# A change to a kernel

A Trainium2 kernel in raw Bass. Each change is traced through the code before it is run; then its result is given, and at the end why.

## The kernel

This version passes the check below. Parts that the changes do not touch are left out, as marked.

~~~python
from contextlib import ExitStack, contextmanager
import concourse.bass as bass
from concourse import mybir
ALU = mybir.AluOpType
ACT = mybir.ActivationFunctionType
AX = mybir.AxisListType
F32 = mybir.dt.float32
F32R = mybir.dt.float32r
P = 128
BANK = 512
class Count:
    def __init__(self, seq, per_seq, credit=0):
        self.base, self.per_seq, self.n = seq * per_seq + credit, per_seq, 0
    def next(self, k=1):
        self.n += k
        return self.base + self.n
    def now(self):
        return self.base + self.n
    def ago(self, k):
        return self.base + (self.n - k)
@contextmanager
def looped(i, times, per_turn):
    before = [(c, c.base, c.n) for c in per_turn]
    for c, k in per_turn.items():
        c.base = c.base + i * k
    yield
    for c, base, n in before:
        assert c.n - n == per_turn[c], (c.n - n, per_turn[c])
        c.base, c.n = base, n + per_turn[c] * times
def macaron_block(nc, x, w_gu, w_dn, w_router, w_qk, w_v, w_out, b_out, expert_rows, key_blocks, out):
    D = x.shape[1]
    KC = D // P
    SEQS = 2
    TOK = x.shape[0] // SEQS
    TT = TOK // P
    HALVES = TOK // BANK
    TPH = TT // HALVES
    NE = w_router.shape[2]
    PAIRS = w_dn.shape[0]
    TILES = 2 * PAIRS
    HEADS, DH = 16, 32
    HG = P // DH
    GROUPS = HEADS // HG
    STACK = 3 * DH
    SCALE = float(DH) ** -0.5
    EPS = 1e-5
    LOOP_PAIRS = (PAIRS - 3) // 2
    assert TILES * P == expert_rows.shape[1] and PAIRS == 3 + 2 * LOOP_PAIRS and HALVES == 2
    A_UNITS = HG * (TT * HALVES + HALVES)
    MOE_AUX = TT + 1 + HALVES + TILES * HALVES
    FINISH = GROUPS * HALVES * (1 + TT)
    ATT_AUX = GROUPS * (2 * HALVES + A_UNITS + HALVES) + FINISH
    AUX = 2 * MOE_AUX + TT + ATT_AUX
    GU = 2 * TILES * HALVES
    DN = 2 * PAIRS * TT + TT
    ST = GROUPS * HALVES * TT * 2
    STEPS = GROUPS * HALVES * TT
    STEP_LINKS = 3 * (7 + TT) + 2 * 9 + GROUPS * 2 * HALVES + HEADS * 2 + GROUPS * HALVES * 3
    assert AUX % 2 == 0 and DN % 2 == 0
    with ExitStack() as ctx:
        def sb(where, name, shape, dt=F32):
            return where.enter_context(nc.sbuf_tensor(name, shape, dt))
        def sem(name):
            return ctx.enter_context(nc.semaphore(name))
# ... lines 65 to 79 left out
        with ExitStack() as moe:
# ... lines 81 to 86 left out
            gu_raw = sb(moe, "gu_raw", [P, 2, 2 * KC * P])
            gu_hi = sb(moe, "gu_hi", [P, 2, 2 * KC * P], F32R)
            gu_lo = sb(moe, "gu_lo", [P, 2, 2 * KC * P], F32R)
            h_sb = sb(moe, "h_sb", [P, 2, D])
            sb(moe, "unused", [P, 1024])
            act_hi = sb(moe, "act_hi", [P, 4, TOK], F32R)
            act_lo = sb(moe, "act_lo", [P, 4, TOK], F32R)
            sel_all = sb(moe, "sel_all", [2 * NE, TILES, P])
            logits_lo = sb(moe, "logits_lo", [P, TT, NE])
            logits = sb(moe, "logits", [P, TT, NE])
            top = sb(moe, "top", [P, TT, 1])
            shifted = sb(moe, "shifted", [P, TT, NE])
            expd = sb(moe, "expd", [P, TT, NE])
            beats = sb(moe, "beats", [P, NE, TT, NE])
            rank = sb(moe, "rank", [P, TT, NE])
            picked = sb(moe, "picked", [P, TT, NE])
            total = sb(moe, "total", [P, TT, 1])
            inv_total = sb(moe, "inv_total", [P, TT, 1])
            combine = sb(moe, "combine", [P, TT, NE])
            combine_s = sb(moe, "combine_s", [P, TT, 2 * NE], F32R)
            combineT = sb(moe, "combineT", [2 * NE, TOK], F32R)
            sel = sb(moe, "sel", [2 * NE, 2, P], F32R)
        with ExitStack() as att:
            qst, kst = [], []
            for slot in range(2):
                qst.append(sb(att, f"qst{slot}", [P, HG, TOK], F32R))
                kst.append(sb(att, f"kst{slot}", [P, HG, TOK], F32R))
            probsT = sb(att, "probsT", [P, 2, HG, BANK])
            block_out = sb(att, "block_out", [P, TT, BANK])
            v_sb = sb(att, "v_sb", [P, TT, D])
            qkT_hi = sb(att, "qkT_hi", [P, 2, BANK], F32R)
            qkT_lo = sb(att, "qkT_lo", [P, 2, BANK], F32R)
            qk_hi = sb(att, "qk_hi", [P, 2, KC, P], F32R)
            with ExitStack() as under_lo:
                qk_raw = sb(under_lo, "qk_raw", [P, 2, KC, P])
            qk_lo = sb(att, "qk_lo", [P, 2, KC, P], F32R)
            first_out = sb(att, "first_out", [P, HALVES, BANK])
# ... lines 124 to 134 left out
        gu_ps = ctx.enter_context(nc.psum_tensor("gu_ps", [P, 4, BANK], F32))
        aux_ps = ctx.enter_context(nc.psum_tensor("aux_ps", [P, 2, BANK], F32))
        dn_ps = ctx.enter_context(nc.psum_tensor("dn_ps", [P, 2, BANK], F32))
        x_in, x_out, const_in, bias_in = sem("x_in"), sem("x_out"), sem("const_in"), sem("bias_in")
        gu_in = [sem("gu_in0"), sem("gu_in1")]
        dn_in, sel_in, attn_w_in, qk_w_in = sem("dn_in"), sem("sel_in"), sem("attn_w_in"), sem("qk_w_in")
        stack_in = [sem(f"stack_in{k}") for k in range(2 * HALVES)]
        head_in = [sem(f"head_in{h}") for h in range(HG)]
# ... lines 143 to 147 left out
        attn_w_hi, qk_w_hi = sem("attn_w_hi"), sem("qk_w_hi")
# ... lines 149 to 152 left out
        out_copied = sem("out_copied")
# ... lines 154 to 156 left out
        aux_drained = sem("aux_drained")
# ... lines 158 to 160 left out
        attn_w_lo, qk_w_lo = sem("attn_w_lo"), sem("qk_w_lo")
        dn_drained = sem("dn_drained")
        below_ready, max_ready = sem("below_ready"), sem("max_ready")
        sums_drained = sem("sums_drained")
        w_ready, outT_ready = sem("w_ready"), sem("outT_ready")
        aux_full, gate_full, up_full, dn_full = sem("aux_full"), sem("gate_full"), sem("up_full"), sem("dn_full")
        scores_full, out_full, v_full = sem("scores_full"), sem("out_full"), sem("v_full")
        probs_used = sem("probs_used")
        x_rows = x.rearrange("(s t p) d -> s p t d", s=SEQS, p=P)
        out_rows = out.rearrange("(s t p) d -> s p t d", s=SEQS, p=P)
        V_AHEAD = 2
        PROJ = [(0, 0), (1, 0), (0, 1), (1, 1)]
        PROJ_STEP = {(0, 0): TT - 1, (1, 0): TT + TPH - 1, (0, 1): 2 * TT - 1, (1, 1): 2 * TT - 1}
        FIRST_STEP = 3
        def queue_bank(k):
            if MOE_AUX + TT <= k < MOE_AUX + TT + ATT_AUX:
                return gu_ps[:, 2 + k % 4, :] if k % 4 < 2 else aux_ps[:, k % 4 - 2, :]
            return aux_ps[:, k % 2, :]
        A_GAP = 4
        def a_units():
            units = []
            for h in range(HG):
                for k in range(TT * HALVES):
                    if h and k == A_GAP:
                        units += [("row", h - 1, n) for n in range(HALVES)]
                    units.append(("scores", h, k // HALVES, k % HALVES))
            return units + [("row", HG - 1, n) for n in range(HALVES)]
# ... lines 188 to 204 left out
        def last_units():
            half = GROUPS * HALVES - 1
            return [("sum", half)] + [("block", half, j) for j in range(TT)]
        def first_units():
            units = [("v", t) for t in range(TPH)] + [("proj", 0, part, n) for part, n in PROJ]
            units += [("v", t) for t in range(TPH, TPH + V_AHEAD)]
            rest = [("v", t) for t in range(TPH + V_AHEAD, TT)] + [("proj", 1, part, n) for part, n in PROJ]
            maxima = [("A", 0, u) for u in a_units()]
            for k, u in enumerate(rest):
                units += maxima[len(maxima) * k // len(rest):len(maxima) * (k + 1) // len(rest)]
                units.append(u)
            return units
        def all_units():
            order = [u for u in first_units() if u[0] != "v"]
            for st, places in enumerate(attention_steps()):
                for u in sum(places, []):
                    order.append(("A", st // (HALVES * TT) + 1, u) if u[0] in ("scores", "row") else u)
            return order + last_units()
        NUMBER = {u: k for k, u in enumerate(all_units())}
        assert len(NUMBER) == ATT_AUX
        UNIT_DMAS = 16 * 3 * HG
        STACKED = GROUPS - 1
        HEAD_DMAS = 16 * 3 * 2 * HALVES
        block = ctx.enter_context(nc.Block())
        @block.sync
        def _(sp):
            sp.sem_inc(x_out, 16)
            sp.dma_start(router_raw[:], w_router).then_inc(const_in, 16)
            sp.dma_start(key_rows[STACK:STACK + 2 * TT, :], key_blocks).then_inc(const_in, 16)
            with sp.Fori(0, SEQS) as seq:
                hi_c, lo_c = Count(seq, 2 * TILES), Count(seq, 2 * TILES)
                dhi_c, dlo_c = Count(seq, 2 * PAIRS), Count(seq, 2 * PAIRS)
                drained_c = Count(seq, AUX, 2)
                scores_c = Count(seq, ST)
                dn_c = Count(seq, DN, 2)
                def load_moe():
                    sp.dma_start(sel_all[:].rearrange("e j r -> e (j r)"), expert_rows).then_inc(sel_in, 16)
                    with sp.Fori(0, PAIRS) as i:
                        with looped(i, PAIRS, {hi_c: 2, lo_c: 2, dhi_c: 1, dlo_c: 1}):
                            for s in range(2):
                                sp.wait_ge(gu_hi_done, hi_c.next())
                                sp.wait_ge(gu_lo_done, lo_c.next())
                                sp.dma_start(gu_raw[:, s, :], w_gu[i * 2 + s]).then_inc(gu_in[s], 16)
                            sp.wait_ge(dn_hi_done, dhi_c.next())
                            sp.wait_ge(dn_lo_done, dlo_c.next())
                            sp.dma_start(dn_raw[:].rearrange("p a d -> p (a d)"), w_dn[i]).then_inc(dn_in, 16)
                sp.wait_ge(x_out, seq * 16 + 16)
                sp.dma_start(x_sb[:], x_rows[seq]).then_inc(x_in, 16)
                load_moe()
                sp.wait_ge(gu_hi_done, hi_c.now() + 2)
                sp.wait_ge(gu_lo_done, lo_c.now() + 2)
                sp.dma_start(gu_raw[:].rearrange("p a d -> p (a d)"), w_v).then_inc(attn_w_in, 16)
                before_units = drained_c.next(MOE_AUX + TT)
                for g in range(GROUPS):
                    if g == 0:
                        sp.wait_ge(aux_drained, before_units)
                        sp.dma_start(first_out[:, 0, :], b_out.partition_broadcast(P)).then_inc(bias_in, 16)
                    else:
                        sp.wait_ge(aux_drained, before_units + (NUMBER[("proj", g - 1) + PROJ[-1]] + 1))
                    sp.dma_start(qk_raw[:].rearrange("p a c f -> p (a c f)"), w_qk[g]).then_inc(qk_w_in, 16)
                    if g == 1:
                        for h in range(HG):
                            for k, (part, n) in enumerate(PROJ):
                                for r in range(3):
                                    sp.dma_start((kst if part else qst)[0][r * DH:(r + 1) * DH, h, n * BANK:(n + 1) * BANK].bitcast(F32),
                                                 block_out[h * DH:(h + 1) * DH, 2 * k + (r == 2 - part), :]).then_inc(head_in[h], 16)
                    for k, (part, n) in enumerate(PROJ if g else []):
                        sp.wait_ge(aux_drained, before_units + (NUMBER[("proj", g, part, n)] + 1))
                        for r in range(3):
                            src = qkT_lo if r == 2 - part else qkT_hi
                            for h in range(HG):
                                sp.dma_start((kst if part else qst)[g % 2][r * DH:(r + 1) * DH, h, n * BANK:(n + 1) * BANK].bitcast(F32),
                                             src[h * DH:(h + 1) * DH, k % 2, :].bitcast(F32)).then_inc(stack_in[k], 16)
                scores_c.next(ST)
                sp.wait_ge(scores_full, scores_c.now())
                sp.dma_start(gu_raw[:].rearrange("p a d -> p (a d)"), w_out).then_inc(attn_w_in, 16)
                dn_c.next(PAIRS * TT + TT)
                sp.wait_ge(dn_drained, dn_c.now())
                load_moe()
                dn_c.next(PAIRS * TT)
                sp.wait_ge(dn_drained, dn_c.now())
                sp.dma_start(out_rows[seq], x_sb[:]).then_inc(x_out, 16)
            sp.wait_ge(x_out, 16 * (SEQS + 1))
        @block.gpsimd
        def _(pool):
            nc.gpsimd.memset(ident[:], 0.0).then_inc(ident_zero, 1)
            nc.gpsimd.memset(one_col[:], 0.0).then_inc(ident_zero, 1)
            pool.wait_ge(ident_zero, 2)
            nc.gpsimd.memset(one_col[:, DH - 1:DH], 1.0).then_inc(consts_done, 1)
            nc.gpsimd.affine_select(out=ident[:], in_=ident[:], compare_op=ALU.not_equal, fill=1.0, base=0,
                                    pattern=[[-1, P]], channel_multiplier=1).then_inc(consts_done, 1)
            with pool.Fori(0, SEQS) as seq:
                drained_c = Count(seq, AUX, 2)
                drained_c.next(MOE_AUX + TT)
                pool.wait_ge(bias_in, seq * 16 + 16)
                pool.wait_ge(aux_drained, drained_c.now())
                for t in range(TT):
                    nc.gpsimd.tensor_tensor(x_sb[:, t, :], x_sb[:, t, :], first_out[:, 0, :], ALU.add).then_inc(bias_added, 1)
                first = drained_c.now()
                for half in range(GROUPS * HALVES):
                    for j in range(1, TT):
                        pool.wait_ge(aux_drained, first + (NUMBER[("block", half, j)] + 1))
                        if half or j > 1:
                            pool.wait_ge(terms_added, seq * (GROUPS * HALVES * (TT - 1)) + (half * (TT - 1) + j - 1))
                        nc.gpsimd.tensor_tensor(acc[:], acc[:], term[:, j % 2, :], ALU.add).then_inc(terms_added, 1)
        @block.scalar
        def _(act):
# ... lines 312 to 318 left out
            with act.Fori(0, SEQS) as seq:
# ... lines 320 to 330 left out
                def layer_norm():
                    act.wait_ge(var_ready, var_c.next())
                    nc.scalar.activation(ln[:, 1, :], ln[:, 0, :], ACT.Sqrt).then_inc(std_ready, 1)
                    act.wait_ge(ln_ready, ln_c.next())
                    for t in range(TT):
                        if t >= 2:
                            act.wait_ge(aux_full, full_c.next())
                        nc.scalar.activation(h_sb[:, t % 2, :], x_sb[:, t, :], ACT.Identity,
                                             scale=ln[:, 4, t:t + 1], bias=ln[:, 5, t:t + 1]).then_inc(h_ready, 1)
                    full_c.next(2)
                def split_gu(s, j):
                    act.wait_ge(gu_in[s], gin_c[s].next() * 16)
                    nc.scalar.activation(sel[:, s, :], sel_all[:, bass.ds(j, 1), :], ACT.Copy)
                    nc.scalar.activation(gu_hi[:, s, :], gu_raw[:, s, :], ACT.Copy).then_inc(gu_hi_done, 1)
# ... lines 345 to 359 left out
                def moe(split_v):
                    act.wait_ge(sel_in, sel_c.next() * 16)
                    split_gu(0, 0)
                    split_gu(1, 1)
                    layer_norm()
                    act.wait_ge(shifted_ready, shifted_c.next())
                    nc.scalar.activation(expd[:], shifted[:], ACT.Exp).then_inc(exp_ready, 1)
                    pair(0, True, first=True)
                    pair(1, True, first=True)
                    per = {gin_c[0]: 2, gin_c[1]: 2, din_c: 2, gate_c: 4 * HALVES, up_c: 4 * HALVES,
                           freed_c: 4 * HALVES, dn_c: 2 * TT}
                    with act.Fori(0, LOOP_PAIRS) as i:
                        with looped(i, LOOP_PAIRS, per):
                            for k in range(2):
                                dn_c.next(TT)
                                pair(i * 2 + 2 + k, True, s0=2 * k)
                    dn_c.next(TT)
                    pair(PAIRS - 1, False)
                    act.wait_ge(up_full, up_c.now())
                    if split_v:
                        act.wait_ge(attn_w_in, seq * 32 + 16)
                        nc.scalar.activation(gu_hi[:], gu_raw[:], ACT.Copy).then_inc(attn_w_hi, 1)
                    dn_c.next(2 * TT)
# ... lines 383 to 386 left out
                def ones_for_max(slot):
                    for h in range(HG):
                        nc.scalar.activation(kst[slot][STACK:STACK + 2 * TT, h, :].rearrange("r (j k) -> r j k", k=P),
                                             key_rows[STACK:STACK + 2 * TT, :].unsqueeze(2).to_broadcast([2 * TT, TT, P]),
                                             ACT.Copy).then_inc(ones_in_stack, 1)
                def split_qk(g):
                    act.wait_ge(qk_w_in, qin_c.next() * 16)
                    nc.scalar.activation(qk_hi[:], qk_raw[:], ACT.Copy).then_inc(qk_w_hi, 1)
                split_qk(0)
                act.wait_ge(aux_drained, drained_c.now())
                ones_for_max(0)
                nc.scalar.activation(beta[:].rearrange("p t h d -> p (t h d)"), hT_hi[:].rearrange("p c t -> p (c t)")[:, 0:TT * P],
                                     ACT.Copy, scale=0.0).then_inc(beta_zero, 1)
                act.wait_ge(beta_zero, seq + 1)
                def blocks_beta(h):
                    act.wait_ge(below_ready, below_c.next())
                    nc.scalar.activation(beta[:, :, h, 0:TT], below_max[:], ACT.Exp, scale=SCALE).then_inc(beta_ready, 1)
                def copy_block(step):
                    half, j = divmod(step, TT)
                    act.wait_ge(out_full, out_c.next())
                    if half:
                        act.wait_ge(aux_drained, drained_c.base + (drained_c.n + NUMBER[("block", half - 1, j)] + 1))
                    nc.scalar.activation(block_out[:, j, :], dn_ps[:, 0, :], ACT.Copy).then_inc(out_copied, 1)
                for u in first_units():
                    if u[0] == "v":
                        act.wait_ge(v_full, seq * TT + (u[1] + 1))
                        nc.scalar.activation(v_sb[:, u[1], :], gu_ps[:, u[1] % 2, :], ACT.Copy).then_inc(v_drained, 1)
                    if u == ("v", TT - 1):
                        ones_for_max(1)
# ... lines 416 to 419 left out
                for step, places in enumerate(attention_steps()):
                    if step < STEPS:
                        for pr in range(2):
                            act.wait_ge(scores_full, scores_c.next())
                            if pr == 0:
                                act.wait_ge(probs_used, used_c.next())
                            nc.scalar.activation(probsT[:, step % 2, 2 * pr:2 * pr + 2, :],
                                                 gu_ps[:, 0:2, :], ACT.Exp, scale=SCALE).then_inc(probs_ready, 1)
# ... lines 428 to 431 left out
                    for u in sum(places, []):
                        if u[0] == "row" and u[2] == 0:
                            blocks_beta(u[1])
                    g = step // (HALVES * TT)
                    if step == g * HALVES * TT and g + 2 < GROUPS:
                        split_qk(g + 2)
                act.wait_ge(attn_w_in, seq * 32 + 32)
                nc.scalar.activation(gu_hi[:], gu_raw[:], ACT.Copy).then_inc(attn_w_hi, 1)
                dn_c.next(TT)
                full_c.n = AUX - MOE_AUX
                moe(False)
                assert dn_c.n == DN and gate_c.n == GU and used_c.n == STEPS
        @block.vector
        def _(dve):
# ... lines 446 to 456 left out
            ins.then_inc(router_ready, 1)
            v.tensor_reduce(in_head[:], ident[:].rearrange("p (h d) -> p h d", d=DH), AX.X, ALU.add).then_inc(router_ready, 1)
            dve.wait_ge(router_ready, 2)
            v.tensor_copy(head_rows[:].rearrange("p (h d) -> p h d", d=DH),
                          in_head[:].to_broadcast([P, HG, DH])).then_inc(router_ready, 1)
            dve.wait_ge(const_in, 32)
            v.tensor_copy(router[:, :, 0:NE], router_raw[:]).then_inc(router_ready, 1)
            dve.wait_ge(router_ready, 4)
            v.tensor_tensor(router[:, :, NE:2 * NE], router_raw[:], router[:, :, 0:NE].bitcast(F32),
                            ALU.subtract).then_inc(router_ready, 1)
            with dve.Fori(0, SEQS) as seq:
                step_c = Count(seq, STEP_LINKS)
# ... lines 469 to 475 left out
                def link(ins):
                    ins.then_inc(dve_step, 1)
                    dve.wait_ge(dve_step, step_c.next())
                def aux_unit():
                    bank = queue_bank(full_c.n)
                    dve.wait_ge(aux_full, full_c.next())
                    drained_c.next()
                    return bank
# ... lines 484 to 537 left out
                def split_gu(s):
                    dve.wait_ge(gu_hi_done, ghi_c.next())
                    v.tensor_tensor(gu_lo[:, s, :], gu_raw[:, s, :], gu_hi[:, s, :].bitcast(F32),
                                    ALU.subtract).then_inc(gu_lo_done, 1)
                def evacuate(s0, split_next):
# ... lines 543 to 545 left out
                    for s in range(2):
                        for n in range(HALVES):
# ... lines 548 to 558 left out
                            v.tensor_tensor(act_lo[:, s0 + s, cols], acts[:, n, :],
                                            act_hi[:, s0 + s, cols].bitcast(F32), ALU.subtract).then_inc(act_ready, 1)
                        if split_next:
                            split_gu(s)
                def add_down():
                    for t in range(TT):
                        at = dn_c.n % 2
                        dve.wait_ge(dn_full, dn_c.next())
                        v.scalar_tensor_tensor(out=x_sb[:, t, :], in0=dn_ps[:, at, :], scalar=0.5, in1=x_sb[:, t, :],
                                               op0=ALU.mult, op1=ALU.add).then_inc(dn_drained, 1)
                def moe(split_v):
                    layer_norm()
                    split_gu(0)
                    split_gu(1)
                    route()
                    evacuate(0, True)
                    evacuate(2, True)
                    add_down()
                    per = {full_c: 4 * HALVES, drained_c: 4 * HALVES, silu_c: 4 * HALVES, up_c: 4 * HALVES,
                           acts_c: 4 * HALVES, act_hi_c: 4 * HALVES, ghi_c: 4, dhi_c: 2, dn_c: 2 * TT}
                    with dve.Fori(0, LOOP_PAIRS) as i:
                        with looped(i, LOOP_PAIRS, per):
                            evacuate(0, True)
                            add_down()
                            evacuate(2, True)
                            add_down()
                    evacuate(0, False)
                    add_down()
                    if split_v:
                        dve.wait_ge(attn_w_hi, seq * 2 + 1)
                        v.tensor_tensor(gu_lo[:], gu_raw[:], gu_hi[:].bitcast(F32), ALU.subtract).then_inc(attn_w_lo, 1)
                    add_down()
                    dve.wait_ge(dn_drained, dn_c.now() + 2)
                dve.wait_ge(x_in, seq * 16 + 16)
                moe(True)
                layer_norm()
                def split_qk():
                    dve.wait_ge(qk_w_hi, qhi_c.next())
                    v.tensor_tensor(qk_lo[:], qk_raw[:], qk_hi[:].bitcast(F32), ALU.subtract).then_inc(qk_w_lo, 1)
                split_qk()
                def proj_unit(g, part, n):
                    k = PROJ.index((part, n))
                    if g:
                        hi, lo = qkT_hi[:, k % 2, :], qkT_lo[:, k % 2, :]
                    else:
                        hi, lo = block_out[:, 2 * k, :].bitcast(F32R), block_out[:, 2 * k + 1, :]
                    if g > 1 or g and k >= 2:
                        before, quarter = divmod((g - 1) * 2 * HALVES + k - 2, 2 * HALVES)
                        dve.wait_ge(stack_in[quarter], seq * (STACKED * UNIT_DMAS) + (before + 1) * UNIT_DMAS)
                    ps = aux_unit()
                    link(v.tensor_copy(hi, ps))
                    v.tensor_tensor(lo, ps, hi.bitcast(F32), ALU.subtract).then_inc(aux_drained, 1)
                def a_unit(g, u):
                    if u[0] == "scores":
                        _, h, qt, kh = u
                        ps = aux_unit().rearrange("p (j k) -> p j k", k=P)
                        v.tensor_reduce(block_max[:, qt, kh * TPH:(kh + 1) * TPH], ps, AX.X, ALU.max).then_inc(aux_drained, 1)
                        if (qt, kh) == (TT - 1, HALVES - 1):
                            dve.wait_ge(aux_drained, drained_c.now())
                            v.tensor_scalar(neg_max[:], block_max[:], -1.0, None, ALU.mult)
                            link(v.tensor_reduce(full_max[:], block_max[:], AX.X, ALU.max))
                            if g or h:
                                dve.wait_ge(beta_ready, seq * HEADS + (g * HG + h))
                            v.tensor_tensor(below_max[:], block_max[:], full_max[:].to_broadcast([P, TT, TT]),
                                            ALU.subtract).then_inc(below_ready, 1)
                            link(v.tensor_copy(neg_max_s[:, :, :, 0], neg_max[:]))
                            v.tensor_tensor(neg_max_s[:, :, :, 1], neg_max[:], neg_max_s[:, :, :, 0].bitcast(F32),
                                            ALU.subtract).then_inc(max_ready, 1)
                    else:
                        _, h, n = u
# ... lines 629 to 631 left out
                def weights(half):
                    n = half % HALVES
                    dve.wait_ge(probs_used, seq * STEPS + (2 + (half + 1) * TT))
                    if half:
                        dve.wait_ge(terms_added, seq * (GROUPS * HALVES * (TT - 1)) + (half * (TT - 1) - 1))
                    v.tensor_tensor(term[:, 0, :], dn_ps[:, 1, :], betaT[:, n * BANK:(n + 1) * BANK],
                                    ALU.mult).then_inc(sums_drained, 1)
                    dve.wait_ge(sums_drained, seq * (GROUPS * HALVES) + (half + 2))
                    link(v.tensor_copy(w_hi[:], term[:, 0, :]))
                    v.tensor_tensor(w_lo[:], term[:, 0, :], w_hi[:].bitcast(F32), ALU.subtract).then_inc(w_ready, 1)
                def finish_unit(u):
                    if u[0] == "sum":
                        ps = aux_unit()
                        v.reciprocal(inv_sum[:], ps).then_inc(aux_drained, 1)
                        return
                    _, half, j = u
                    ps = aux_unit()
                    if j >= 3:
                        dve.wait_ge(terms_added, seq * (GROUPS * HALVES * (TT - 1)) + (half * (TT - 1) + j - 2))
                    if j == 0 and half > HALVES:
                        dve.wait_ge(outT_ready, seq * (GROUPS * HALVES) + half)
                    dve.wait_ge(out_copied, seq * STEPS + (half * TT + j + 2))
                    out = term[:, j % 2, :] if j else acc[:]
                    v.tensor_tensor(out, block_out[:, j, :], ps, ALU.mult).then_inc(aux_drained, 1)
                def split_out(src, half):
                    g, n = divmod(half, HALVES)
                    cols = slice(n * BANK, (n + 1) * BANK)
                    link(v.tensor_copy(hT_hi[:, g, cols], src))
                    v.tensor_tensor(hT_lo[:, g, cols], src, hT_hi[:, g, cols].bitcast(F32),
                                    ALU.subtract).then_inc(outT_ready, 1)
                def finish(half):
                    dve.wait_ge(terms_added, seq * (GROUPS * HALVES * (TT - 1)) + (half + 1) * (TT - 1))
                    if half == 0:
                        dve.wait_ge(bias_added, (seq + 1) * TT)
                    if half < HALVES:
                        link(v.tensor_tensor(first_out[:, half, :], acc[:], inv_sum[:], ALU.mult))
                        return
                    if half == HALVES:
                        for k in range(HALVES):
                            split_out(first_out[:, k, :], k)
                    link(v.tensor_tensor(acc[:], acc[:], inv_sum[:], ALU.mult))
                    split_out(acc[:], half)
# ... lines 674 to 678 left out
                    elif u[0] == "A":
                        a_unit(0, u[2])
                for step, places in enumerate(attention_steps()):
                    g = step // (HALVES * TT)
                    if step == g * HALVES * TT + 1 and g + 2 < GROUPS:
                        split_qk()
                    if step % TT == 1 and step > 2 * TT:
                        finish(step // TT - 2)
                    for place in range(3):
                        for u in places[place]:
                            if u[0] in ("scores", "row"):
                                a_unit(g + 1, u)
                            elif u[0] == "proj":
                                proj_unit(*u[1:])
                            elif u[0] == "beta":
                                v.tensor_copy(betaT[:, u[2] * BANK:(u[2] + 1) * BANK], aux_unit()).then_inc(aux_drained, 1)
                            else:
                                finish_unit(u)
                        if place == 1 and step and step % TT == 0:
                            weights(step // TT - 1)
                finish(GROUPS * HALVES - 2)
                for u in last_units():
                    finish_unit(u)
                finish(GROUPS * HALVES - 1)
                dve.wait_ge(attn_w_hi, seq * 2 + 2)
                v.tensor_tensor(gu_lo[:], gu_raw[:], gu_hi[:].bitcast(F32), ALU.subtract).then_inc(attn_w_lo, 1)
                dve.wait_ge(bias_added, (seq + 1) * TT)
                for t in range(TT):
                    at = dn_c.n % 2
                    dve.wait_ge(dn_full, dn_c.next())
                    v.tensor_tensor(x_sb[:, t, :], dn_ps[:, at, :], x_sb[:, t, :], ALU.add).then_inc(dn_drained, 1)
                dve.wait_ge(dn_drained, dn_c.now() + 2)
                moe(False)
                assert step_c.n == STEP_LINKS, step_c.n
                assert full_c.n == AUX and dn_c.n == DN and up_c.n == GU
        @block.tensor
        def _(pe):
            def product(ps, lhs, rhs, last=None):
                parts = [(c, a, b) for a, b in ((0, 0), (0, 1), (1, 0)) for c in range(KC)]
                for n, (c, a, b) in enumerate(parts):
                    mm = pe.matmul(ps, lhs(c, a), rhs(c, b), start=n == 0, stop=n == len(parts) - 1)
                return mm
# ... lines 721 to 723 left out
            with pe.Fori(0, SEQS) as seq:
# ... lines 725 to 735 left out
                def aux_bank():
                    k = aux_c.n
                    aux_c.next()
                    pe.wait_ge(aux_drained, aux_c.ago(2) if MOE_AUX + TT <= k < MOE_AUX + TT + ATT_AUX else aux_c.now())
                    return queue_bank(k)
                def drained(unit):
                    pe.wait_ge(aux_drained, aux_c.base + (unit + 1 + 2))
                def hT(lo, c, cols):
                    return (hT_lo if lo else hT_hi)[:, c, cols]
                def layer_norm():
                    for t in range(TT):
                        pe.wait_ge(h_ready, h_c.next())
                        ps = aux_bank()
                        for c in range(KC):
                            mm = pe.transpose(ps[:, c * P:(c + 1) * P], h_sb[:, t % 2, c * P:(c + 1) * P], ident[:])
                        mm.then_inc(aux_full, 1)
                def unit(s, n, before_combine=None):
                    sl, cols = s % 2, slice(n * BANK, (n + 1) * BANK)
                    def w(part):
                        return lambda c, lo: (gu_lo if lo else gu_hi)[:, sl, (part * KC + c) * P:(part * KC + c + 1) * P]
                    pe.wait_ge(silu_ready, gate_c.next())
                    product(gu_ps[:, n, :], w(0), lambda c, lo: hT(lo, c, cols)).then_inc(gate_full, 1)
                    if before_combine:
                        before_combine()
                    ps = aux_bank()
                    pe.matmul(ps, sel[:, sl, :], combineT[:, cols], start=True, stop=True).then_inc(aux_full, 1)
                    pe.wait_ge(acts_done, up_c.next())
                    product(gu_ps[:, 2 + n, :], w(1), lambda c, lo: hT(lo, c, cols)).then_inc(up_full, 1)
                def gate_up(s0, before_combine=None):
                    for s in range(2):
                        pe.wait_ge(gu_hi_done, ghi_c.next())
                        pe.wait_ge(gu_lo_done, glo_c.next())
                        for n in range(HALVES):
                            unit(s, n, before_combine if (s, n) == (0, 0) else None)
# ... lines 770 to 782 left out
                def moe():
                    first = aux_c.n
                    layer_norm()
                    ps = aux_bank()
                    for t in range(TT):
                        drained(first + t)
                        cols = slice(t * P, (t + 1) * P)
                        lg = ps[:, t * 2 * NE:(t + 1) * 2 * NE]
                        for c in range(KC):
                            pe.matmul(lg, hT_hi[:, c, cols], router[:, c, :], start=c == 0, stop=False)
                        for c in range(KC):
                            mm = pe.matmul(lg[:, 0:NE], hT_lo[:, c, cols], router[:, c, 0:NE], start=False, stop=c == KC - 1)
                    mm.then_inc(aux_full, 1)
                    gate_up(0, before_combine=combine_rows)
                    gate_up(2)
                    down(0)
                    per = {aux_c: 4 * HALVES, gate_c: 4 * HALVES, up_c: 4 * HALVES, ghi_c: 4, glo_c: 4,
                           dhi_c: 2, dlo_c: 2, act_c: 4 * HALVES, dn_c: 2 * TT}
                    with pe.Fori(0, LOOP_PAIRS) as i:
                        with looped(i, LOOP_PAIRS, per):
                            gate_up(0)
                            down(2)
                            gate_up(2)
                            down(0)
                    gate_up(0)
                    down(2)
                    down(0)
                def combine_rows():
                    pe.wait_ge(combine_ready, cw_c.next())
                    for n in range(HALVES):
                        ps = aux_bank()
                        for q in range(TPH):
                            mm = pe.transpose(ps[0:2 * NE, q * P:(q + 1) * P],
                                              combine_s[:, n * TPH + q, :].bitcast(F32), ident[:])
                        mm.then_inc(aux_full, 1)
                    drained(aux_c.n - 1)
# ... lines 819 to 823 left out
                def w512(c, lo):
                    w = (gu_lo if lo else gu_hi)[:].rearrange("p a (b d) -> p (a b) d", d=D)
                    return w[:, c, :]
                pe.wait_ge(silu_ready, gate_c.now() + 2)
                def v_tile(t):
                    pe.wait_ge(v_drained, seq * TT + (t + 1))
                    product(gu_ps[:, t % 2, :], lambda c, lo: hT(lo, c, slice(t * P, (t + 1) * P)), w512).then_inc(v_full, 1)
                def proj_unit(g, part, n):
                    if (part, n) == PROJ[0]:
                        pe.wait_ge(qk_w_hi, qhi_c.next())
                        pe.wait_ge(qk_w_lo, qlo_c.next())
                    ps = aux_bank()
                    product(ps, lambda c, lo: (qk_lo if lo else qk_hi)[:, part, c, :],
                            lambda c, lo: hT(lo, c, slice(n * BANK, (n + 1) * BANK))).then_inc(aux_full, 1)
# ... lines 838 to 857 left out
                def beta_unit(g, n):
                    if n == 0:
                        pe.wait_ge(beta_ready, seq * HEADS + (g + 1) * HG)
                    ps = aux_bank()
                    for c in range(TPH):
                        mm = pe.transpose(ps[:, c * P:(c + 1) * P],
                                          beta[:, n * TPH + c, :, :].rearrange("p h d -> p (h d)"), ident[:])
                    mm.then_inc(aux_full, 1)
                def finish_unit(u):
                    if u[0] == "sum":
                        pe.wait_ge(w_ready, seq * (GROUPS * HALVES) + (u[1] + 1))
                        lhs = head_rows[:]
                    else:
                        lhs = block_rows[:, u[2], :]
                    ps = aux_bank()
                    pe.matmul(ps, lhs, w_hi[:], start=True, stop=False)
                    pe.matmul(ps, lhs, w_lo[:], start=False, stop=True).then_inc(aux_full, 1)
                def probs_v(step):
                    half, kt = divmod(step, TT)
                    g = half // HALVES
                    probs_c.next(2)
                    pe.wait_ge(probs_ready, probs_c.now())
                    pe.wait_ge(out_copied, seq * STEPS + (step + 1))
                    for h in range(HG):
                        mm = pe.matmul(dn_ps[h * DH:(h + 1) * DH, 0, :], v_sb[:, kt, g * P + h * DH:g * P + (h + 1) * DH],
                                       probsT[:, step % 2, h, :], start=True, stop=True, tile_position=(0, h * DH))
                    mm.then_inc(out_full, 1)
                def row_sums(step):
                    half, kt = divmod(step, TT)
                    if kt == 0:
                        pe.wait_ge(sums_drained, seq * (GROUPS * HALVES) + (half + 1))
                    for h in range(HG):
                        mm = pe.matmul(dn_ps[h * DH:(h + 1) * DH, 1, :], one_col[:, DH - 1 - kt:2 * DH - 1 - kt],
                                       probsT[:, step % 2, h, :], start=kt == 0, stop=kt == TT - 1,
                                       tile_position=(0, h * DH))
                    mm.then_inc(probs_used, 1)
                before_units = aux_c.n
                for u in first_units():
# ... lines 896 to 902 left out
                for step, places in enumerate(attention_steps()):
# ... lines 904 to 909 left out
                    for place in range(3):
                        if place < 2 and step < STEPS:
                            pe.wait_ge(probs_ready, scores_c.next())
                            for h in (2 * place, 2 * place + 1):
                                mm = pe.matmul(gu_ps[:, h % 2, :], kst[g % 2][0:STACK + 2 * TT, h, kt * P:(kt + 1) * P],
                                               qst[g % 2][0:STACK + 2 * TT, h, n * BANK:(n + 1) * BANK], start=True, stop=True)
                            mm.then_inc(scores_full, 1)
                        if place == 2 and step:
                            row_sums(step - 1)
# ... lines 919 to 925 left out
                            else:
                                finish_unit(u)
                        if place == 0 and step:
                            probs_v(step - 1)
                for u in last_units():
                    finish_unit(u)
                drained(aux_c.n - 1)
                pe.wait_ge(attn_w_hi, seq * 2 + 2)
                pe.wait_ge(attn_w_lo, seq * 2 + 2)
                pe.wait_ge(outT_ready, (seq + 1) * (GROUPS * HALVES))
                for t in range(TT):
                    at = dn_c.n % 2
                    pe.wait_ge(dn_drained, dn_c.next())
                    product(dn_ps[:, at, :], lambda c, lo: hT(lo, c, slice(t * P, (t + 1) * P)), w512).then_inc(dn_full, 1)
                moe()
                assert aux_c.n == AUX and dn_c.n == DN and up_c.n == GU
    return nc
def kernel(L0_attn_x, L0_attn_w_qkv, L0_attn_w_out, L0_attn_b_out, L0_ffn_gate_up_proj, L0_ffn_down_proj,
           L0_ffn_router_w):
    import numpy as np
    import concourse.bacc as bacc
    from concourse.bass_utils import run_bass_kernel_spmd
    def own(a):
        return np.ascontiguousarray(a)
    shape = L0_attn_x.shape
    D = shape[-1]
    KC = D // P
    E, H2, _ = L0_ffn_gate_up_proj.shape
    H = H2 // 2
    TILES = E * H // P
# ... lines 956 to 966 left out
    expert_rows = np.tile(np.equal(np.arange(E)[:, None], rows[None, :]), (2, 1)).astype(np.float32)
# ... lines 968 to 973 left out
    args = [nc.dram_tensor(n, a.shape, F32, kind="ExternalInput").ap() for n, a in arrays.items()]
    out = nc.dram_tensor("out", arrays["x"].shape, F32, kind="ExternalOutput").ap()
# ... lines 976 to 979 left out
~~~

## The check

Each version is built for the chip and then run in the instruction-level simulator with its race detector on. The run must end, and the outputs must be finite and agree with the reference within bounds. A version can fail by a data race, a semaphore race, a deadlock, NaN or inf, wrong values, a read of memory that it has not written, or a refusal by the build. The simulator fills memory that was never written with NaN and refuses most reads of bytes that still belong to an earlier tile.

## Change 1, to the kernel above

~~~diff
--- before.py
+++ after.py
@@ -92,6 +92,7 @@
             act_hi = sb(moe, "act_hi", [P, 4, TOK], F32R)
             act_lo = sb(moe, "act_lo", [P, 4, TOK], F32R)
             sel_all = sb(moe, "sel_all", [2 * NE, TILES, P])
+            sel = sb(moe, "sel", [2 * NE, 2, P], F32R)
             logits_lo = sb(moe, "logits_lo", [P, TT, NE])
             logits = sb(moe, "logits", [P, TT, NE])
             top = sb(moe, "top", [P, TT, 1])
@@ -105,7 +106,6 @@
             combine = sb(moe, "combine", [P, TT, NE])
             combine_s = sb(moe, "combine_s", [P, TT, 2 * NE], F32R)
             combineT = sb(moe, "combineT", [2 * NE, TOK], F32R)
-            sel = sb(moe, "sel", [2 * NE, 2, P], F32R)
         with ExitStack() as att:
             qst, kst = [], []
             for slot in range(2):
@@ -114,6 +114,11 @@
             probsT = sb(att, "probsT", [P, 2, HG, BANK])
             block_out = sb(att, "block_out", [P, TT, BANK])
             v_sb = sb(att, "v_sb", [P, TT, D])
+            with ExitStack() as under_qk:
+                wo_hi = sb(under_qk, "wo_hi", [P, KC, D], F32R)
+                with ExitStack() as under_lo:
+                    wo_raw = sb(under_lo, "wo_raw", [P, KC, D])
+                wo_lo = sb(under_qk, "wo_lo", [P, KC, D], F32R)
             qkT_hi = sb(att, "qkT_hi", [P, 2, BANK], F32R)
             qkT_lo = sb(att, "qkT_lo", [P, 2, BANK], F32R)
             qk_hi = sb(att, "qk_hi", [P, 2, KC, P], F32R)
@@ -168,6 +173,7 @@
         probs_used = sem("probs_used")
         x_rows = x.rearrange("(s t p) d -> s p t d", s=SEQS, p=P)
         out_rows = out.rearrange("(s t p) d -> s p t d", s=SEQS, p=P)
+        WO_STEP = (GROUPS - 1) * HALVES * TT + 1
         V_AHEAD = 2
         PROJ = [(0, 0), (1, 0), (0, 1), (1, 1)]
         PROJ_STEP = {(0, 0): TT - 1, (1, 0): TT + TPH - 1, (0, 1): 2 * TT - 1, (1, 1): 2 * TT - 1}
@@ -224,7 +230,9 @@
         assert len(NUMBER) == ATT_AUX
         UNIT_DMAS = 16 * 3 * HG
         STACKED = GROUPS - 1
-        HEAD_DMAS = 16 * 3 * 2 * HALVES
+        HEAD_DMAS = 16 * 3 * 2
+        def first_slot(part, lo, n):
+            return (part * 2 + lo) * HALVES + n
         block = ctx.enter_context(nc.Block())
         @block.sync
         def _(sp):
@@ -235,10 +243,10 @@
                 hi_c, lo_c = Count(seq, 2 * TILES), Count(seq, 2 * TILES)
                 dhi_c, dlo_c = Count(seq, 2 * PAIRS), Count(seq, 2 * PAIRS)
                 drained_c = Count(seq, AUX, 2)
-                scores_c = Count(seq, ST)
                 dn_c = Count(seq, DN, 2)
+                def load_sel():
+                    sp.dma_start(sel_all[:].rearrange("e j r -> e (j r)"), expert_rows).then_inc(sel_in, 16)
                 def load_moe():
-                    sp.dma_start(sel_all[:].rearrange("e j r -> e (j r)"), expert_rows).then_inc(sel_in, 16)
                     with sp.Fori(0, PAIRS) as i:
                         with looped(i, PAIRS, {hi_c: 2, lo_c: 2, dhi_c: 1, dlo_c: 1}):
                             for s in range(2):
@@ -250,6 +258,7 @@
                             sp.dma_start(dn_raw[:].rearrange("p a d -> p (a d)"), w_dn[i]).then_inc(dn_in, 16)
                 sp.wait_ge(x_out, seq * 16 + 16)
                 sp.dma_start(x_sb[:], x_rows[seq]).then_inc(x_in, 16)
+                load_sel()
                 load_moe()
                 sp.wait_ge(gu_hi_done, hi_c.now() + 2)
                 sp.wait_ge(gu_lo_done, lo_c.now() + 2)
@@ -264,10 +273,12 @@
                     sp.dma_start(qk_raw[:].rearrange("p a c f -> p (a c f)"), w_qk[g]).then_inc(qk_w_in, 16)
                     if g == 1:
                         for h in range(HG):
-                            for k, (part, n) in enumerate(PROJ):
+                            for part in range(2):
                                 for r in range(3):
-                                    sp.dma_start((kst if part else qst)[0][r * DH:(r + 1) * DH, h, n * BANK:(n + 1) * BANK].bitcast(F32),
-                                                 block_out[h * DH:(h + 1) * DH, 2 * k + (r == 2 - part), :]).then_inc(head_in[h], 16)
+                                    at = first_slot(part, r == 2 - part, 0)
+                                    sp.dma_start((kst if part else qst)[0][r * DH:(r + 1) * DH, h, :].bitcast(F32),
+                                                 block_out[h * DH:(h + 1) * DH, at:at + HALVES, :].rearrange("p a b -> p (a b)")
+                                                 ).then_inc(head_in[h], 16)
                     for k, (part, n) in enumerate(PROJ if g else []):
                         sp.wait_ge(aux_drained, before_units + (NUMBER[("proj", g, part, n)] + 1))
                         for r in range(3):
@@ -275,12 +286,11 @@
                             for h in range(HG):
                                 sp.dma_start((kst if part else qst)[g % 2][r * DH:(r + 1) * DH, h, n * BANK:(n + 1) * BANK].bitcast(F32),
                                              src[h * DH:(h + 1) * DH, k % 2, :].bitcast(F32)).then_inc(stack_in[k], 16)
-                scores_c.next(ST)
-                sp.wait_ge(scores_full, scores_c.now())
-                sp.dma_start(gu_raw[:].rearrange("p a d -> p (a d)"), w_out).then_inc(attn_w_in, 16)
+                sp.dma_start(wo_raw[:].rearrange("p c d -> p (c d)"), w_out).then_inc(attn_w_in, 16)
+                sp.wait_ge(probs_used, seq * STEPS + (2 + STEPS))
+                load_sel()
+                load_moe()
                 dn_c.next(PAIRS * TT + TT)
-                sp.wait_ge(dn_drained, dn_c.now())
-                load_moe()
                 dn_c.next(PAIRS * TT)
                 sp.wait_ge(dn_drained, dn_c.now())
                 sp.dma_start(out_rows[seq], x_sb[:]).then_inc(x_out, 16)
@@ -435,8 +445,11 @@
                     g = step // (HALVES * TT)
                     if step == g * HALVES * TT and g + 2 < GROUPS:
                         split_qk(g + 2)
-                act.wait_ge(attn_w_in, seq * 32 + 32)
-                nc.scalar.activation(gu_hi[:], gu_raw[:], ACT.Copy).then_inc(attn_w_hi, 1)
+                    if step == WO_STEP:
+                        act.wait_ge(attn_w_in, seq * 32 + 32)
+                        for quarter in stack_in:
+                            act.wait_ge(quarter, (seq + 1) * (STACKED * UNIT_DMAS))
+                        nc.scalar.activation(wo_hi[:], wo_raw[:], ACT.Copy).then_inc(attn_w_hi, 1)
                 dn_c.next(TT)
                 full_c.n = AUX - MOE_AUX
                 moe(False)
@@ -601,7 +614,7 @@
                     if g:
                         hi, lo = qkT_hi[:, k % 2, :], qkT_lo[:, k % 2, :]
                     else:
-                        hi, lo = block_out[:, 2 * k, :].bitcast(F32R), block_out[:, 2 * k + 1, :]
+                        hi, lo = block_out[:, first_slot(part, 0, n), :].bitcast(F32R), block_out[:, first_slot(part, 1, n), :]
                     if g > 1 or g and k >= 2:
                         before, quarter = divmod((g - 1) * 2 * HALVES + k - 2, 2 * HALVES)
                         dve.wait_ge(stack_in[quarter], seq * (STACKED * UNIT_DMAS) + (before + 1) * UNIT_DMAS)
@@ -682,6 +695,9 @@
                     g = step // (HALVES * TT)
                     if step == g * HALVES * TT + 1 and g + 2 < GROUPS:
                         split_qk()
+                    if step == WO_STEP + 1:
+                        dve.wait_ge(attn_w_hi, seq * 2 + 2)
+                        v.tensor_tensor(wo_lo[:], wo_raw[:], wo_hi[:].bitcast(F32), ALU.subtract).then_inc(attn_w_lo, 1)
                     if step % TT == 1 and step > 2 * TT:
                         finish(step // TT - 2)
                     for place in range(3):
@@ -699,11 +715,10 @@
                 finish(GROUPS * HALVES - 2)
                 for u in last_units():
                     finish_unit(u)
-                finish(GROUPS * HALVES - 1)
-                dve.wait_ge(attn_w_hi, seq * 2 + 2)
-                v.tensor_tensor(gu_lo[:], gu_raw[:], gu_hi[:].bitcast(F32), ALU.subtract).then_inc(attn_w_lo, 1)
                 dve.wait_ge(bias_added, (seq + 1) * TT)
                 for t in range(TT):
+                    if t == 2:
+                        finish(GROUPS * HALVES - 1)
                     at = dn_c.n % 2
                     dve.wait_ge(dn_full, dn_c.next())
                     v.tensor_tensor(x_sb[:, t, :], dn_ps[:, at, :], x_sb[:, t, :], ALU.add).then_inc(dn_drained, 1)
@@ -929,14 +944,17 @@
                             probs_v(step - 1)
                 for u in last_units():
                     finish_unit(u)
-                drained(aux_c.n - 1)
+                pe.wait_ge(out_copied, (seq + 1) * STEPS + 1)
                 pe.wait_ge(attn_w_hi, seq * 2 + 2)
                 pe.wait_ge(attn_w_lo, seq * 2 + 2)
-                pe.wait_ge(outT_ready, (seq + 1) * (GROUPS * HALVES))
                 for t in range(TT):
+                    if t % TPH == 0:
+                        pe.wait_ge(outT_ready, seq * (GROUPS * HALVES) + (GROUPS * HALVES - 1 + t // TPH))
                     at = dn_c.n % 2
                     pe.wait_ge(dn_drained, dn_c.next())
-                    product(dn_ps[:, at, :], lambda c, lo: hT(lo, c, slice(t * P, (t + 1) * P)), w512).then_inc(dn_full, 1)
+                    product(dn_ps[:, at, :], lambda c, lo: hT(lo, c, slice(t * P, (t + 1) * P)),
+                            lambda c, lo: (wo_lo if lo else wo_hi)[:, c, :]).then_inc(dn_full, 1)
+                drained(aux_c.n - 1)
                 moe()
                 assert aux_c.n == AUX and dn_c.n == DN and up_c.n == GU
     return nc
~~~

### Trace

1. The hunks, in order.
   - `sel` moves to directly after `sel_all`.
   - `wo_hi`, `wo_raw`, `wo_lo` are declared after `v_sb` and released before `qkT_hi`.
   - `WO_STEP` is added.
   - `HEAD_DMAS` becomes 96, and `first_slot` indexes `block_out`.
   - SP: `scores_c` goes and `load_sel` is split from `load_moe`. Head DMAs are merged, `w_out` goes to `wo_raw`, and the second MoE load waits on `probs_used`.
   - ACT splits `wo_hi` at `WO_STEP`, with waits on `attn_w_in` and `stack_in`.
   - DVE: `proj_unit` uses `first_slot`, `wo_lo` is made at `WO_STEP + 1`, and the last `finish` moves to `t == 2`.
   - PE: new waits precede the output projection, its operands are `wo_*`, and `drained` moves after it.

2. Sizes. KC=4 and D=512 follow from `gu_raw` holding a D-wide weight matrix and `hT_hi[:, g, ...]` with GROUPS=4. HALVES=2 gives TOK=1024, TT=8, TPH=4, STEPS=64. In `att`, qst/kst take 0–64 KiB, `probsT` 64–80, `block_out` 80–96, `v_sb` 96–112. `wo_hi` is 8 KiB at 112–120, and `wo_raw` and `wo_lo` share 120–128. Below them `qkT_hi` is 112–116, `qkT_lo` 116–120, `qk_hi` 120–124, `qk_raw`/`qk_lo` 124–128. The `wo` group therefore fits exactly over the four qk buffers, and the peak does not grow.

3. Does the `w_out` DMA overwrite `qk_hi`/`qk_lo` under a reader? SP's last waits are `aux_drained >= before_units + NUMBER[("proj", 3, part, n)] + 1` for all four quarters. DVE gives these after consuming the PE products that read those weights. The only later `qk_raw` DMA is in the next sequence. Closed.

4. Does `wo_hi` overwrite `qkT_hi`/`qkT_lo` while stack DMAs read them? Each `stack_in[k]` gets 3·4 DMAs of 16, or 192, for each of g=1,2,3: 576 per sequence. ACT waits `(seq + 1) * (STACKED * UNIT_DMAS)`, 576 then 1152, the full count. The Trainium skill's DMA page says only the full increment means all data landed, which is what is awaited here.

5. `wo_lo` over `wo_raw`: `wo_raw` is read elementwise at the address written, with two tensor inputs. The Trainium skill's VectorE page gives `tensor_tensor` no 2-port mode, so no second port runs ahead. DVE waits `attn_w_hi >= seq*2+2`. ACT has finished reading `wo_raw` by then. The values 1 and 2 per sequence are the w_v and w_out splits, and PE waits both splits at `seq*2+2`. `attn_w_in` at 32 per sequence is two DMAs, the second issued long after the first was consumed.

6. Can step 49 deadlock? `WO_STEP` = 3·16+1 = 49. Projection 3 must precede the group 3 maxima, which run in the group 2 steps, so SP has passed its loop by step 48. SP's `w_out` issue needs nothing from ACT at step 49. DVE's wait sits at step 50, behind ACT's step 49. No cycle.

7. Head DMAs. `first_slot` gives part 0: hi 0,1, lo 2,3; part 1: hi 4,5, lo 6,7. For q (part 0) lo is r==2; for k it is r==1, as before. The source `[32, 2, 512]` flattens to 1024, matching `[r*DH:(r+1)*DH, h, :]`. Each `head_in[h]` gets 2·3·16=96, equal to `HEAD_DMAS`. SP waits for the last group-0 projection first, so all eight slots are written. The `head_in` waits themselves are left out.

8. Does the early second `load_sel`/`load_moe` hit live attention data? `probs_used >= seq*64 + 66` matches the credit of 2 in `weights`. In PE's loop `probs_v(63)` and `row_sums(63)` follow all scores; the skill states that matmuls complete in order, so qst, kst, `probsT` and `v_sb` are dead. Still live are, among others, `block_out`, `wo_*`, `betaT`, `w_hi`, `w_lo`, `term` and `acc`. `gu_raw` and `dn_raw` precede `act_hi`; the base of `gu_raw` depends on left-out lines 81–86.

9. Constraints on that base, X. `ones_for_max(0)` writes `kst[0]` while `gu_hi` still serves the v tiles, and group-0 maxima use slot 0 there too. `ones_for_max(1)` comes after the last v tile. This makes it likely that the 24 KiB of gu buffers lie in slot 1, 32–64, so that X lies in 32–40. `sel_all` starts at X+64, that is then 96 or later, after `block_out`. With X=32 the `unused` 4 KiB makes `act_hi` 64–80 and `act_lo` 80–96, an exact alignment. `sel_all` is TILES/2 KiB and `sel` 1 KiB, so both lie in dead `v_sb` for TILES up to 30. This explains the move of `sel`, though the exact TILES is not printed.

10. ACT can now run `split_gu(0,0)` and `split_gu(1,1)` during the output projection. They write `sel` and `gu_hi` after `sel_in` and `gu_in`, both behind `probs_used`. PE no longer reads `gu_hi` for the output, so removing the `dn_drained` wait loses no reader there. `layer_norm` on ACT waits `var_ready`, which DVE produces after the projection is added; later writes to `h_sb`, logits and the tiles over `wo_*` follow that.

11. PE's removed `drained`. The output product writes `dn_ps` banks 0 and 1. Bank 0: `out_copied >= (seq+1)*64+1` covers copy 63, since step s gives s+2 with the credit. Bank 1: DVE `weights(7)` reads it before `w_ready`, which PE awaited in the last `sum` unit. No bank conflict. `drained` still precedes `moe()`.

12. `outT_ready`: for t=0..3 PE waits 7, for t=4..7 it waits 8, per sequence. Finish(2) issues halves 0,1,2, then 3 to 6 one each, so 7 means half 6 is done: all even halves, columns 0–511. Half 7 writes columns 512–1023 of group 3 while PE reads 0–511. Disjoint.

13. Does `finish(7)` at `t == 2` block? DVE drains t=0,1 first, which need only `outT` 7. Then `finish(7)` waits for `terms_added` 56 from Pool, whose block products ended in `last_units`. PE t=2,3 needs t=0,1 drained, and t=4 needs `outT` 8, which comes before DVE's t=2 wait. It proceeds, and `STEP_LINKS` still counts the same links.

14. Removing SP's `scores_full` wait leaves `gu_raw` guarded by the stronger `probs_used`. `load_sel` runs once per MoE, so `sel_in` counts hold. `dn_c` reaches DN as before.

15. Weighing: no fault is found. The riskiest access is the early `sel_all`/`sel` write under the finishing attention, closed by `sp.wait_ge(probs_used, seq * STEPS + (2 + STEPS))` given the placement in step 9. The remaining doubt is that lines 81–86 and TILES are unseen. The forecast is a pass.

Verdict before the run: it passes the check (chance of passing: 80 in 100).

### Result

The version passed the check.

## Why change 1 passed

A near version failed with a data race:

~~~text
PsumBankConflict: PSUM bank conflict (core 0): PE WRITE(dn_ps) and the earlier Activation READ(dn_ps) both use PSUM bank 6, partitions 0-31, and nothing orders them: the earlier instruction is Activation instruction #349 and engine PE is only synchronized with Activation instructions through #348.
Prior Instruction I-2330 : ACT Activation wait:S[aux_drained]>=R[Activation_tmp_2327] out=[dt.float32@block_out_set+3584:[[4096, 128], [1, 512]]] in=[dt.float32@dn_ps_set:[[1024, 128], [1, 512]], 0, 1, 0] func=ActivationFunctionType.Copy  update:S[out_copied]++1
[cut]
~~~

From that version to this one:

~~~diff
--- before.py
+++ after.py
@@ -945,4 +945,5 @@
                 for u in last_units():
                     finish_unit(u)
+                pe.wait_ge(out_copied, (seq + 1) * STEPS + 1)
                 pe.wait_ge(attn_w_hi, seq * 2 + 2)
                 pe.wait_ge(attn_w_lo, seq * 2 + 2)
~~~

The easiest place to break was the first output product writing `dn_ps[:, at, :]` while ACT's last `copy_block` still reads `dn_ps[:, 0, :]`.

Before the change, `drained(aux_c.n - 1)` and the full `outT_ready` wait stood ahead of the products. Both come after DVE's last block unit, which waits for `out_copied` 65, that is, copy 63. The change moves `drained` behind the loop and starts t=0 at `outT_ready` 7, which covers only halves 0 to 6. The last `probs_v` waits for `out_copied` 64, which is copy 62.

So `pe.wait_ge(out_copied, (seq + 1) * STEPS + 1)` now carries the order: copy s brings the count to s+2, so 65 means copy 63.

The near version differs only by lacking that line. Its message names bank 6, `dn_ps` bank 0 after four `gu_ps` and two `aux_ps` banks. The read writes `block_out` at 3584 = 7·512, so j=7, and PE is ordered only through the instruction before it. The cut message does not identify the PE write; it is likely the t=0 product.

The deciding rule is the skill's PSUM page: two engines must not access one bank and quadrant at once, and colliding readers mostly get wrong data. The message reports the same conflict. On a chip: not run.

The trace in hindsight. The forecast was right. Step 11 decided it: it takes `out_copied >= (seq+1)*64+1` as the cover for copy 63, exactly the line missing from the near version, and clears bank 1 through `w_ready`. Steps 12 and 13 recount correctly: 7 means halves 0 to 6, and `finish` of half 7 needs 56 terms.

Step 15 ranks the `sel_all`/`sel` write as riskiest, while the near run broke on `dn_ps`.

Step 6 rests partly on the left-out `attention_steps`. Step 8 places `dn_raw` without a printed declaration, and step 9 infers the base of `gu_raw` and bounds TILES. The pass settles those doubts for this simulator run only.

To carry over. When a wait for the last drained unit is moved behind a PSUM write to start that write earlier, list every reader the old wait covered through other engines, and check that each, such as ACT's last copy out of the bank, is still ordered ahead of that write, for instance by a wait with the count of the last trip.
